# A change to a kernel

A Trainium2 kernel in Tile for eight cores. Each change is traced through the code before it is run; then its result is given, and at the end why.

## The inputs

From the reference program:

~~~python
kernel_name = 'mk_flamingo_gated_d1_seqx_r4_15021d'
~~~

The reference program's inputs, by name, type and shape, before any split over the cores:

~~~text
x: bfloat16 [4, 512, 512]
ctx_2048: bfloat16 [4, 512, 512]
g_xattn: bfloat16 [1]
g_ffn: bfloat16 [1]
L0_ffn_gamma: bfloat16 [512]
L0_ffn_beta: bfloat16 [512]
L0_ffn_mu: bfloat16 [512, 16, 128]
L0_ffn_scale: bfloat16 [1]
L0_ffn_W1: bfloat16 [16, 512, 128]
L0_ffn_b1: bfloat16 [16, 128]
L0_ffn_W2: bfloat16 [16, 128, 512]
L0_ffn_b2: bfloat16 [16, 512]
~~~

## The kernel

This version passes the check below.

~~~python
import concourse.tile as tile
from concourse import mybir
from concourse.libnrt import (
    PhysicalAddress,
    get_dma_mask_from_physical,
    logical_to_physical_core_id,
)
from concourse.masks import make_identity
BF = mybir.dt.bfloat16
F32 = mybir.dt.float32
ALU = mybir.AluOpType
ACT = mybir.ActivationFunctionType
AX = mybir.AxisListType
ENG = mybir.EngineType
MESH = ("core_a", "core_b")
EPS = 1e-5
EXP_SAFE = 30.0
MAGIC_FLOOR = 24576.0
def input_shard_spec():
    return {
        "x": (MESH, "hbm", None),
        "ctx_2048": (MESH, "hbm", None),
        "L0_ffn_mu": (None, ("hbm",) + MESH, None),
        "L0_ffn_W1": ("hbm", None, None),
        "L0_ffn_b1": ("hbm", None),
        "L0_ffn_W2": ("hbm", None, None),
        "L0_ffn_b2": ("hbm", None),
    }
def route(arm, rank):
    chip = arm.logical - arm.logical % 8
    phys = logical_to_physical_core_id(chip + rank, arm.node_id_4)
    pa = PhysicalAddress.from_phys(phys)
    mask = get_dma_mask_from_physical(arm.pa.phys, phys)
    return dict(pid=pa.pnc, routing_id=pa.rid, dma_engine_mask=mask)
def fallback(tc, k):
    nc = tc.nc
    V, S, G, T = nc.vector, nc.scalar, nc.gpsimd, nc.tensor
    pp, ptp = k["pp"], k["ptp"]
    EA, EB, XW, W2, b2b, mu, ident = (k[n] for n in ("EA", "EB", "XW", "W2", "b2b", "mu", "ident"))
    hT, so, b1, x1 = (k[n] for n in ("hT", "so", "b1", "x1"))
    o = k["out"][:].rearrange("b n d -> (b n d)").rearrange("(r p t d) -> p r t d", r=8, p=128, t=2)
    with tc.sbuf_pool(name="fb", bufs=1) as fp:
        idf = fp.tile([128, 128], F32, name="idf")
        V.tensor_copy(idf[:], ident[:])
        L = fp.tile([128, 4, 1024], F32, name="L")
        nmx = fp.tile([128, 4], F32, name="nmx")
        sm = fp.tile([128, 4], F32, name="fsm")
        rns = [k["rn"][:, 0:1], k["rn"][:, 1:2], k["rnp"][:, 0:1], k["rnp"][:, 1:2]]
        for nt in range(4):
            for g in range(2):
                pl = pp.tile([128, 512], F32, name="fpl", tag="ps")
                for c in range(4):
                    T.matmul(pl[:], k["lhs"](nt, c), mu[:, 2 * g : 2 * g + 2, c], start=c == 0, stop=c == 3)
                V.tensor_scalar(L[:, nt, g * 512 : (g + 1) * 512], pl[:], rns[nt], None, ALU.mult)
            V.tensor_reduce(nmx[:, nt : nt + 1], L[:, nt], AX.X, ALU.max, negate=True)
            S.activation(EA[:, nt], L[:, nt], ACT.Exp, bias=nmx[:, nt : nt + 1], accum_out=sm[:, nt : nt + 1])
        for s in range(8):
            pt = ptp.tile([128, 512], BF, name="fpt", tag="pt")
            for nt in range(4):
                T.transpose(pt[:, nt * 128 : (nt + 1) * 128], EA[:, nt, s * 128 : (s + 1) * 128], ident[:])
            V.tensor_copy(EB[:, s], pt[:])
        for s in range(8):
            pl = pp.tile([128, 512], F32, name="fpl2", tag="ps")
            for nt in range(4):
                T.transpose(pl[:, nt * 128 : (nt + 1) * 128], L[:, nt, s * 128 : (s + 1) * 128], idf[:])
            cm = fp.tile([128, 1], F32, name=f"cm{s}")
            V.tensor_reduce(cm[:], pl[:], AX.X, ALU.max, negate=True)
            es = fp.tile([128, 512], BF, name=f"es{s}")
            S.activation(es[:], pl[:], ACT.Exp, bias=cm[:])
            pt = ptp.tile([128, 512], BF, name="fpt2", tag="pt")
            for nt in range(4):
                T.transpose(pt[:, nt * 128 : (nt + 1) * 128], es[:, nt * 128 : (nt + 1) * 128], ident[:])
            V.tensor_copy(EA[:, :, s * 128 : (s + 1) * 128], pt[:].rearrange("p (a b) -> p a b", b=128))
        for e in range(8):
            ph = pp.tile([128, 130], F32, name="fph", tag="ps")
            for nt in range(4):
                T.matmul(ph[:, 0:129], EA[:, nt, e * 128 : (e + 1) * 128], XW[:, nt, e, 0:129], start=nt == 0, stop=nt == 3)
            rc = fp.tile([128, 1], F32, name=f"rc{e}")
            V.reciprocal(rc[:], ph[:, 128:129])
            hs = fp.tile([128, 128], BF, name=f"fhs{e}")
            V.tensor_scalar(hs[:], ph[:, 0:128], rc[:], None, ALU.mult)
            pt = ptp.tile([128, 128], BF, name="fpt3", tag="pt")
            T.transpose(pt[:], hs[:], ident[:])
            S.activation(hT[:, e], pt[:], ACT.Gelu, bias=b1[:, e : e + 1])
            po = pp.tile([128, 512], F32, name="fpo", tag="ps")
            T.matmul(po[:], hT[:, e], W2[:, e], start=True, stop=True)
            V.tensor_tensor(so[:, e], po[:], b2b[:, e], ALU.add)
        pay = fp.tile([128, 2, 1028], F32, name="pay")
        for t in range(2):
            V.tensor_copy(pay[:, t, 0:512], x1[:, t])
            for q in range(2):
                nt = 2 * q + t
                pc = pp.tile([128, 512], F32, name="fpc", tag="ps")
                for s in range(8):
                    T.matmul(pc[:], EB[:, s, nt * 128 : (nt + 1) * 128], so[:, s], start=s == 0, stop=s == 7)
                V.tensor_copy(pay[:, t, 512 + 256 * q : 768 + 256 * q].bitcast(BF), pc[:])
                V.tensor_copy(pay[:, t, 1024 + 2 * q : 1025 + 2 * q], nmx[:, nt : nt + 1])
                V.tensor_copy(pay[:, t, 1025 + 2 * q : 1026 + 2 * q], sm[:, nt : nt + 1])
        allp = fp.tile([128, 8, 1028], F32, name="allp")
        w = fp.tile([128, 6], F32, name="w")
        for t in range(2):
            with tc.collective(replica_groups=[list(range(8))], shared_outs=[allp[:]], sems=1) as cc:
                n = cc.remote_dma_broadcast_einops(allp[:], pay[:, t], remote_sem=cc.sems[0], repeat="R p f -> S p R f")
                cc.wait_inc(cc.sems[0], n, acquire=[allp[:]])
            for r in range(8):
                sides = [(r, 0), (r ^ 1, 1)]
                st = [allp[:, a, 1024 + 2 * q : 1026 + 2 * q] for a, q in sides]
                V.tensor_tensor(w[:, 0:1], st[0][:, 0:1], st[1][:, 0:1], ALU.min)
                for i in range(2):
                    S.activation(w[:, 1 + i : 2 + i], st[i][:, 0:1], ACT.Exp, scale=-1.0, bias=w[:, 0:1])
                V.tensor_scalar(w[:, 3:4], st[0][:, 1:2], w[:, 1:2], None, ALU.mult)
                V.scalar_tensor_tensor(w[:, 4:5], st[1][:, 1:2], w[:, 2:3], w[:, 3:4], ALU.mult, ALU.add)
                V.reciprocal(w[:, 5:6], w[:, 4:5])
                V.tensor_scalar(w[:, 5:6], w[:, 5:6], k["th"][:, 1:2], None, ALU.mult)
                V.tensor_scalar(w[:, 1:3], w[:, 1:3], w[:, 5:6], None, ALU.mult)
                y = fp.tile([128, 512], BF, name=f"fy{r % 4}", tag=f"fy{r % 4}")
                x_ = allp[:, r, 0:512]
                for i, (a, q) in enumerate(sides):
                    u = allp[:, a, 512 + 256 * q : 768 + 256 * q].bitcast(BF)
                    V.scalar_tensor_tensor(x_ if i == 0 else y[:], u, w[:, 1 + i : 2 + i], x_, ALU.mult, ALU.add)
                G.dma_start(out=o[:, r, t], in_=y[:])
def kernel(tc: tile.TileContext, ins: dict, outs: list) -> None:
    nc = tc.nc
    x_d, ctx_d = ins["x"], ins["ctx_2048"]
    mu_d = ins["L0_ffn_mu"]
    out = outs[0]
    order = tc.manual_schedule(engines={ENG.PE, ENG.Activation, ENG.DVE, ENG.Pool})
    V, S, G, T = nc.vector, nc.scalar, nc.gpsimd, nc.tensor
    with (
        tc.sbuf_pool(name="const", bufs=1) as cp,
        tc.psum_pool(name="ps", bufs=5) as pp,
        tc.psum_pool(name="pt", bufs=3) as ptp,
    ):
        flag = cp.tile([1, 1], mybir.dt.int32, name="flag")
        x1 = cp.tile([128, 2, 512], F32, name="x1")
        rn = cp.tile([128, 2], F32, name="rn")
        b1 = cp.tile([128, 8], F32, name="b1")
        th = cp.tile([128, 2], F32, name="th")
        EA = cp.tile([128, 4, 1024], BF, name="EA")
        EB = cp.tile([128, 8, 512], BF, name="EB")
        hT = cp.tile([128, 8, 128], BF, name="hT")
        so = cp.tile([128, 8, 512], BF, name="so")
        with tc.sbuf_pool(name="wk", bufs=1) as wp, order:
            wTs = cp.tile([128, 4, 256], BF, name="wTs")
            wT = cp.tile([128, 2, 4, 256], BF, name="wT")
            e1s = cp.tile([128, 514], F32, name="e1s")
            e1r = cp.tile([128, 514], F32, name="e1r")
            snd = [cp.tile([128, 130], F32, name=f"snd{t}") for t in range(4)]
            rcv = [cp.tile([128, 130], F32, name=f"rcv{t}") for t in range(4)]
            yout = [cp.tile([128, 256], BF, name=f"yout{i}") for i in range(4)]
            gat = [cp.tile([128, 8, 256], BF, name=f"gat{i}") for i in range(4)]
            warm = wp.tile([128, 4], F32, name="warm")
            V.memset(warm[:], 0.0)
            ctx_sb = wp.tile([128, 2, 512], BF, name="ctx_sb")
            x_sb = cp.tile([128, 2, 512], BF, name="x_sb")
            cv = ctx_d[0].rearrange("(nb p) k -> p nb k", p=128)
            nc.sync.dma_start(out=ctx_sb[:, 0], in_=cv[:, 0])
            nc.scalar.dma_start(out=ctx_sb[:, 1], in_=cv[:, 1])
            nc.sync.dma_start(out=x_sb[:], in_=x_d[0].rearrange("(p t) d -> p t d", t=2))
            S.activation(warm[:, 0:1], warm[:, 1:2], ACT.Tanh)
            sc3 = cp.tile([128, 3], BF, name="sc3")
            for i, k in enumerate(("g_xattn", "g_ffn", "L0_ffn_scale")):
                G.dma_start(out=sc3[:, i : i + 1], in_=ins[k][:].partition_broadcast(128))
            mq = cp.tile([128, 4, 256], BF, name="mq")
            mu = cp.tile([128, 4, 4, 256], BF, name="mu")
            nc.sync.dma_start(out=mq[:], in_=mu_d[:].rearrange("(p c) e s -> p c (e s)", p=128))
            gam = cp.tile([128, 512], BF, name="gam")
            bet = cp.tile([128, 512], BF, name="bet")
            nc.sync.dma_start(out=gam[:], in_=ins["L0_ffn_gamma"][:].partition_broadcast(128))
            nc.sync.dma_start(out=bet[:], in_=ins["L0_ffn_beta"][:].partition_broadcast(128))
            b1r = wp.tile([8, 128], BF, name="b1r")
            nc.sync.dma_start(out=b1r[:], in_=ins["L0_ffn_b1"][:])
            W1 = cp.tile([128, 8, 4, 128], BF, name="W1")
            for g in range(2):
                eg = slice(4 * g, 4 * g + 4)
                nc.sync.dma_start(out=W1[:, eg], in_=ins["L0_ffn_W1"][eg].rearrange("e (p c) h -> p e c h", p=128))
            W2 = cp.tile([128, 8, 512], BF, name="W2")
            b2b = cp.tile([128, 8, 512], BF, name="b2b")
            ident = cp.tile([128, 128], BF, name="ident")
            make_identity(nc, ident[:])
            nhalf = cp.tile([128, 8], F32, name="nhalf")
            G.memset(nhalf[:], -0.5)
            ones = cp.tile([128, 128], BF, name="ones")
            G.memset(ones[:], 1.0)
            XW = cp.tile([128, 4, 8, 132], BF, name="XW")
            G.memset(XW[:, :, :, 128:129], 1.0)
            def rsqrt(o, i):
                G.tensor_tensor(o, i, nhalf[:, 0 : i.shape[-1]], ALU.pow)
            with tc.collective(
                replica_groups=[list(range(8))],
                shared_outs=[wT[:], mu[:], e1r[:]] + [t_[:] for t_ in rcv + gat],
                sems=12,
            ) as cc:
                amw = wp.tile([128, 8], BF, name="amw")
                for nb in range(2):
                    V.tensor_reduce(amw[:, 4 * nb : 4 * nb + 4], ctx_sb[:, nb].rearrange("p (b k) -> p b k", k=128), AX.X, ALU.max, apply_absolute_value=True)
                pa = ptp.tile([8, 128], BF, name="pa", tag="pt")
                T.transpose(pa[:], amw[:], ident[:])
                sm = wp.tile([128, 2], F32, name="sm")
                nm = wp.tile([128, 2], F32, name="nm")
                vs = wp.tile([128, 2], F32, name="vs")
                rs = wp.tile([128, 2], F32, name="rs")
                scr = wp.tile([128, 512], BF, name="scr")
                xc = wp.tile([128, 2, 512], F32, name="xc")
                xcb = xc[:].rearrange("p a (b k) -> p (a b) k", k=128)
                am = wp.tile([128, 8], F32, name="am")
                saf = wp.tile([128, 8], F32, name="saf")
                scx = wp.tile([128, 8], F32, name="scx")
                dqx = wp.tile([128, 8], F32, name="dqx")
                qx = wp.tile([128, 8, 128], F32, name="qx")
                px = wp.tile([128, 8, 128], F32, name="px")
                wx = wp.tile([128, 8, 128], F32, name="wx")
                rx = wp.tile([128, 8, 128], BF, name="rx")
                dgx = wp.tile([128, 8, 128], BF, name="dgx")
                xT = wp.tile([128, 4, 256], BF, name="xT")
                def x_sum(t):
                    S.activation(scr[:], x_sb[:, t], ACT.Copy, accum_out=sm[:, t : t + 1])
                def x_mean(t):
                    V.tensor_scalar(nm[:, t : t + 1], sm[:, t : t + 1], -1.0 / 512, None, ALU.mult)
                def x_center(t):
                    S.activation(xc[:, t], x_sb[:, t], ACT.Identity, bias=nm[:, t : t + 1])
                def x_var(t):
                    S.activation(scr[:], x_sb[:, t], ACT.Square, bias=nm[:, t : t + 1], accum_out=vs[:, t : t + 1])
                def x_rstd(t):
                    V.tensor_scalar(rs[:, t : t + 1], vs[:, t : t + 1], 1.0 / 512, EPS, ALU.mult, ALU.add)
                    rsqrt(rs[:, t : t + 1], rs[:, t : t + 1])
                def x_max(t):
                    sl = slice(t * 4, t * 4 + 4)
                    V.tensor_reduce(am[:, sl], xcb[:, sl], AX.X, ALU.max, apply_absolute_value=True)
                def x_scale(t):
                    sl = slice(t * 4, t * 4 + 4)
                    V.tensor_scalar(saf[:, sl], am[:, sl], rs[:, t : t + 1], 1e-4, ALU.mult, ALU.max)
                    V.reciprocal(scx[:, sl], saf[:, sl])
                    V.tensor_scalar(scx[:, sl], scx[:, sl], rs[:, t : t + 1], 448.0, ALU.mult, ALU.mult)
                    V.tensor_scalar(dqx[:, sl], saf[:, sl], 1.0 / 448.0, None, ALU.mult)
                def x_q(t):
                    sl = slice(t * 4, t * 4 + 4)
                    V.tensor_tensor(qx[:, sl], xcb[:, sl], scx[:, sl].unsqueeze(2).to_broadcast([128, 4, 128]), ALU.mult)
                def x_p(t):
                    sl = slice(t * 4, t * 4 + 4)
                    S.activation(px[:, sl], qx[:, sl], ACT.Abs, scale=1048576.0)
                def x_round_a(t):
                    sl = slice(t * 4, t * 4 + 4)
                    V.scalar_tensor_tensor(wx[:, sl], px[:, sl], MAGIC_FLOOR, qx[:, sl], ALU.max, ALU.add)
                def x_round_b(t):
                    sl = slice(t * 4, t * 4 + 4)
                    V.scalar_tensor_tensor(rx[:, sl], px[:, sl], MAGIC_FLOOR, wx[:, sl], ALU.max, ALU.subtract)
                def x_diag(t, lo=0, hi=4):
                    for i in range(t * 4 + lo, t * 4 + hi):
                        G.tensor_scalar(dgx[:, i], ident[:], dqx[:, i : i + 1], None, ALU.mult)
                def x_flip(t):
                    pt = pp.tile([128, 4, 128], F32, name="ptx", tag="ps")
                    for kb in range(4):
                        T.matmul(pt[:, kb], rx[:, t * 4 + kb], dgx[:, t * 4 + kb], start=True, stop=True)
                    S.activation(xT[:, :, t * 128 : (t + 1) * 128], pt[:], ACT.Copy)
                x_sum(0)
                musq = wp.tile([128, 4, 256], BF, name="musq")
                def mu_sq(*cs):
                    for c in cs:
                        G.tensor_tensor(musq[:, c], mq[:, c], mq[:, c], ALU.mult)
                mu_sq(0, 1)
                amc = wp.tile([8, 1], BF, name="amc")
                V.tensor_reduce(amc[:], pa[:], AX.X, ALU.max)
                pb = pp.tile([128, 8], F32, name="pb", tag="ps")
                T.matmul(pb[:], amc[:].to_broadcast([8, 128]), ident[0:8, 0:8], start=True, stop=True)
                x_mean(0)
                x_center(0)
                safw = wp.tile([128, 8], F32, name="safw")
                V.tensor_scalar(safw[:], pb[:], 1e-6, None, ALU.max)
                scw = wp.tile([128, 8], F32, name="scw")
                V.reciprocal(scw[:], safw[:])
                V.tensor_scalar(scw[:], scw[:], 448.0, None, ALU.mult)
                qw = wp.tile([128, 2, 512], F32, name="qw")
                pw = wp.tile([128, 2, 512], F32, name="pw")
                ww = wp.tile([128, 2, 512], F32, name="ww")
                rw = wp.tile([128, 2, 512], BF, name="rw")
                for kb in range(4):
                    sl = slice(kb * 128, (kb + 1) * 128)
                    V.tensor_scalar(qw[:, 0, sl], ctx_sb[:, 0, sl], scw[:, kb : kb + 1], None, ALU.mult)
                for kb in range(4):
                    sl = slice(kb * 128, (kb + 1) * 128)
                    S.activation(qw[:, 1, sl], ctx_sb[:, 1, sl], ACT.Copy, scale=scw[:, 4 + kb : 5 + kb])
                    if kb == 1:
                        S.activation(pw[:, 0], qw[:, 0], ACT.Abs, scale=1048576.0)
                S.activation(pw[:, 1], qw[:, 1], ACT.Abs, scale=1048576.0)
                S.activation(th[:], sc3[:, 0:2], ACT.Tanh)
                x_var(0)
                mu_sq(2, 3)
                x_max(0)
                dqw = wp.tile([128, 8], F32, name="dqw")
                pn = pp.tile([128, 2], F32, name="pn", tag="ps")
                rmu = wp.tile([128, 2], F32, name="rmu")
                ptw0 = ptp.tile([128, 4, 128], BF, name="ptw0", tag="pt")
                ptw1 = [pp.tile([128, 2, 128], BF, name=f"ptw1{h}", tag="ps") for h in range(2)]
                ptw = [[ptw0[:, kb] for kb in range(4)], [ptw1[kb // 2][:, kb % 2] for kb in range(4)]]
                wTv = wTs[:].rearrange("p a (b k) -> p a b k", k=128)
                def w_flip(nb):
                    for kb in range(4):
                        T.transpose(ptw[nb][kb], rw[:, nb, kb * 128 : (kb + 1) * 128], ident[:])
                def w_out(nb, lo, hi):
                    for kb in range(lo, hi):
                        S.activation(wTv[:, kb, nb], ptw[nb][kb], ACT.Copy, scale=dqw[:, 4 * nb + kb : 4 * nb + kb + 1])
                def keep_warm(n):
                    pw_ = pp.tile([128, 512], F32, name="pw_", tag="ps")
                    for i in range(n):
                        T.matmul(pw_[:], ident[:], x_sb[:, 0], start=i == 0, stop=i == n - 1)
                V.scalar_tensor_tensor(ww[:, 0], pw[:, 0], MAGIC_FLOOR, qw[:, 0], ALU.max, ALU.add)
                V.scalar_tensor_tensor(rw[:, 0], pw[:, 0], MAGIC_FLOOR, ww[:, 0], ALU.max, ALU.subtract)
                for s in range(2):
                    for c in range(4):
                        T.matmul(pn[:, s : s + 1], musq[:, c, s * 128 : (s + 1) * 128], ones[:, 0:1], start=c == 0, stop=c == 3)
                w_flip(0)
                V.tensor_scalar(rmu[:], pn[:], 1e-24, None, ALU.max)
                rsqrt(rmu[:], rmu[:])
                V.tensor_scalar(dqw[:], safw[:], th[:, 0:1], 1.0 / 448.0, ALU.mult, ALU.mult)
                V.scalar_tensor_tensor(ww[:, 1], pw[:, 1], MAGIC_FLOOR, qw[:, 1], ALU.max, ALU.add)
                w_out(0, 0, 4)
                x_rstd(0)
                V.scalar_tensor_tensor(rw[:, 1], pw[:, 1], MAGIC_FLOOR, ww[:, 1], ALU.max, ALU.subtract)
                w_flip(1)
                keep_warm(7)
                x_scale(0)
                x_diag(0, 0, 1)
                V.tensor_tensor(wTv[:, 0:2, 1], ptw1[0][:], dqw[:, 4:6].unsqueeze(2).to_broadcast([128, 2, 128]), ALU.mult)
                w_out(1, 2, 4)
                x_sum(1)
                for arm in tc.SwitchCoreId([ENG.Pool], n=128):
                    r = arm.logical % 8
                    for to in (r ^ 1, r):
                        cc.remote_dma(wT[:, r % 2], wTs[:], remote_sem=cc.sems[1], **route(arm, to))
                x_q(0)
                x_p(0)
                x_diag(0, 1, 4)
                x_mean(1)
                x_center(1)
                x_var(1)
                rhl = wp.tile([128, 2, 2], BF, name="rhl")
                V.tensor_copy(rhl[:, 0], rmu[:])
                V.tensor_tensor(rhl[:, 1], rmu[:], rhl[:, 0], ALU.subtract)
                x_round_a(0)
                x_round_b(0)
                x_rstd(1)
                rmb = wp.tile([128, 256], F32, name="rmb")
                pr = pp.tile([128, 2, 128], F32, name="pr", tag="ps")
                for j in range(2):
                    for k in range(2):
                        T.matmul(pr[:, j], rhl[:, k, j : j + 1].to_broadcast([128, 128]), ident[:], start=k == 0, stop=k == 1)
                S.activation(rmb[:], pr[:].rearrange("p a b -> p (a b)"), ACT.Copy)
                x_flip(0)
                keep_warm(2)
                for c in range(4):
                    G.tensor_tensor(mq[:, c], mq[:, c], rmb[:], ALU.mult)
                x_max(1)
                for arm in tc.SwitchCoreId([ENG.Pool], n=128):
                    r = arm.logical % 8
                    for to in (r ^ 4, r ^ 6, r ^ 2, r):
                        cc.remote_dma(mu[:, r // 2], mq[:], remote_sem=cc.sems[10], **route(arm, to))
                x_scale(1)
                x_q(1)
                x_p(1)
                x_diag(1, 0, 2)
                cc.wait_inc(cc.sems[1], 32, acquire=[wT[:]])
                st2 = wp.tile([128, 2, 6], F32, name="st2")
                mv2 = wp.tile([128, 2, 2], F32, name="mv2")
                r2 = wp.tile([128, 2], F32, name="r2")
                ssq = wp.tile([128, 2], F32, name="ssq")
                junk = wp.tile([128, 512], BF, name="junk")
                xg = wp.tile([128, 2, 512], F32, name="xg")
                xl = cp.tile([128, 2, 512], BF, name="xl")
                e1v = e1s[:, 0:512].bitcast(BF).rearrange("p (c n) -> p c n", c=4)
                pms = {}
                def attend(t):
                    pm = pp.tile([128, 512], F32, name="pm", tag="ps")
                    pms[t] = pm
                    T.matmul(pm[:], ident[:], x_sb[:, t], start=True, stop=False)
                    for kb in range(4):
                        T.matmul(pm[:], xT[:, kb, t * 128 : (t + 1) * 128], wT[:, :, kb], start=False, stop=kb == 3)
                def ln_a(t):
                    pm = pms[t]
                    V.bn_stats(st2[:, t], pm[:])
                    V.bn_aggr(mv2[:, t], st2[:, t])
                    V.tensor_scalar(r2[:, t : t + 1], mv2[:, t, 1:2], 1.0 + EPS, EPS * EPS, ALU.mult, ALU.add)
                    rsqrt(r2[:, t : t + 1], r2[:, t : t + 1])
                    V.scalar_tensor_tensor(xg[:, t], pm[:], mv2[:, t, 0:1], gam[:], ALU.subtract, ALU.mult)
                    S.activation(x1[:, t], pm[:], ACT.Copy)
                def ln_b(t):
                    V.scalar_tensor_tensor(xl[:, t], xg[:, t], r2[:, t : t + 1], bet[:], ALU.mult, ALU.add)
                    if t == 0:
                        x_round_a(1)
                        x_round_b(1)
                    pt = ptp.tile([128, 4, 128], BF, name="ptn", tag="pt")
                    for c in range(4):
                        T.transpose(pt[:, c], xl[:, t, c::4], ident[:])
                    if t == 0:
                        S.activation(e1v[:, :, 0:128], pt[:], ACT.Copy)
                    else:
                        V.tensor_copy(e1v[:, :, 128:256], pt[:])
                    S.activation(junk[:], xl[:, t], ACT.Square, accum_out=ssq[:, t : t + 1])
                def ln_c(t):
                    V.tensor_scalar(rn[:, t : t + 1], ssq[:, t : t + 1], 1e-24, None, ALU.max)
                    rsqrt(rn[:, t : t + 1], rn[:, t : t + 1])
                    V.tensor_scalar(rn[:, t : t + 1], rn[:, t : t + 1], sc3[:, 2:3], None, ALU.mult)
                attend(0)
                keep_warm(13)
                late = wT[:, 0, 0, 0:1]
                V.tensor_copy(W2[:, 0, 0:1], late)
                V.tensor_copy(b2b[:, 0, 0:1], late)
                nc.sync.dma_start(out=W2[:], in_=ins["L0_ffn_W2"][:].rearrange("e p d -> p e d"))
                nc.sync.dma_start(out=b2b[:], in_=ins["L0_ffn_b2"][:].partition_broadcast(128))
                ln_a(0)
                x_diag(1, 2, 4)
                ln_b(0)
                pb1 = ptp.tile([128, 8], BF, name="pb1", tag="pt")
                T.transpose(pb1[:], b1r[:], ident[0:8, 0:8])
                rsum2 = wp.tile([128, 4, 2], F32, name="rsum2")
                rsum = cp.tile([128, 4], F32, name="rsum")
                e1w = e1r[:, 0:512].bitcast(BF).rearrange("p (c n) -> p c n", c=4)
                rnp = e1r[:, 512:514]
                def lhs(nt, c):
                    return (e1v, e1w)[nt // 2][:, c, (nt % 2) * 128 : (nt % 2 + 1) * 128]
                def proj(nt, gs=(0, 1)):
                    for g in gs:
                        px_ = pp.tile([128, 4, 128], F32, name="pxw", tag="ps")
                        for c in range(4):
                            T.matmul(px_[:], lhs(nt, c), W1[:, g * 4 : g * 4 + 4, c], start=c == 0, stop=c == 3)
                        o_ = XW[:, nt, g * 4 : g * 4 + 4, 0:128]
                        if g == 1 or nt < 2:
                            S.activation(o_, px_[:], ACT.Copy)
                        else:
                            V.tensor_copy(o_, px_[:])
                def logits(nt, midway=None):
                    sc = rn[:, nt : nt + 1] if nt < 2 else rnp[:, nt - 2 : nt - 1]
                    for g in range(2):
                        pl = pp.tile([128, 512], F32, name="pl", tag="ps")
                        for c in range(4):
                            T.matmul(pl[:], lhs(nt, c), mu[:, 2 * g : 2 * g + 2, c], start=c == 0, stop=c == 3)
                            if g == 1 and c == 1 and midway:
                                midway()
                        S.activation(EA[:, nt, g * 512 : (g + 1) * 512], pl[:], ACT.Exp, scale=sc, accum_out=rsum2[:, nt, g : g + 1])
                def flip(s):
                    pt = ptp.tile([128, 512], BF, name="ptE", tag="pt")
                    for nt in range(4):
                        T.transpose(pt[:, nt * 128 : (nt + 1) * 128], EA[:, nt, s * 128 : (s + 1) * 128], ident[:])
                    if s in (2, 3, 4, 5):
                        S.activation(EB[:, s], pt[:], ACT.Copy)
                    else:
                        V.tensor_copy(EB[:, s], pt[:])
                x_flip(1)
                proj(0, (0,))
                attend(1)
                ln_c(0)
                proj(0, (1,))
                ln_a(1)
                cc.wait_inc(cc.sems[10], 48, acquire=[mu[:]])
                logits(0, lambda: ln_b(1))
                ln_c(1)
                V.tensor_copy(e1s[:, 512:514], rn[:])
                for arm in tc.SwitchCoreId([ENG.Pool], n=128):
                    r = arm.logical % 8
                    cc.remote_dma(e1r[:], e1s[:], remote_sem=cc.sems[0], **route(arm, r ^ 1))
                V.tensor_copy(b1[:], pb1[:])
                sq = wp.tile([1, 1], F32, name="sq")
                V.tensor_tensor(sq[:], sc3[0:1, 2:3], sc3[0:1, 2:3], ALU.mult)
                V.tensor_scalar(flag[:], sq[:], EXP_SAFE * EXP_SAFE, None, ALU.is_gt)
                proj(1)
                logits(1)
                cc.wait_inc(cc.sems[0], 16, acquire=[e1r[:]])
                logits(2)
                logits(3)
                S.activation(warm[:, 2:3], warm[:, 1:2], ACT.Gelu)
                V.tensor_tensor(rsum[:], rsum2[:, :, 0], rsum2[:, :, 1], ALU.add)
                V.tensor_copy(snd[0][:, 128:130], rsum[:, 2:4])
                hs = wp.tile([128, 8, 128], BF, name="hs")
                rcs = wp.tile([128, 8], F32, name="rcs")
                def hid_a(k):
                    ph = pp.tile([128, 2, 130], F32, name="ph", tag="ps")
                    for j in range(2):
                        e = 2 * k + j
                        for nt in range(4):
                            T.matmul(ph[:, j, 0:129], EA[:, nt, e * 128 : (e + 1) * 128], XW[:, nt, e, 0:129], start=nt == 0, stop=nt == 3)
                    V.reciprocal(rcs[:, 2 * k : 2 * k + 2], ph[:, :, 128])
                    for j in range(2):
                        e = 2 * k + j
                        V.tensor_scalar(hs[:, e], ph[:, j, 0:128], rcs[:, e : e + 1], None, ALU.mult)
                def hid_b(k):
                    pt = ptp.tile([128, 2, 128], BF, name="pth", tag="pt")
                    for j in range(2):
                        e = 2 * k + j
                        T.transpose(pt[:, j], hs[:, e], ident[:])
                    for j in range(2):
                        e = 2 * k + j
                        S.activation(hT[:, e], pt[:, j], ACT.Gelu, bias=b1[:, e : e + 1])
                def slot_out(e):
                    po = pp.tile([128, 512], F32, name="po", tag="ps")
                    T.matmul(po[:], hT[:, e], W2[:, e], start=True, stop=True)
                    if e in (1, 3, 5):
                        S.activation(so[:, e], po[:], ACT.Copy)
                        G.tensor_tensor(so[:, e], so[:, e], b2b[:, e], ALU.add)
                    else:
                        V.tensor_tensor(so[:, e], po[:], b2b[:, e], ALU.add)
                proj(2, (0,))
                proj(3, (0,))
                flip(0)
                flip(1)
                hid_a(0)
                hid_a(1)
                proj(2, (1,))
                hid_b(0)
                proj(3, (1,))
                hid_b(1)
                flip(2)
                flip(3)
                slot_out(1)
                hid_a(2)
                slot_out(0)
                hid_a(3)
                flip(4)
                flip(5)
                slot_out(3)
                hid_b(2)
                slot_out(2)
                flip(6)
                hid_b(3)
                flip(7)
                slot_out(5)
                slot_out(4)
                slot_out(6)
                slot_out(7)
                def combine(nt, lo=0, hi=512):
                    pc = pp.tile([128, hi - lo], F32, name="pc", tag="ps")
                    for s in range(8):
                        T.matmul(pc[:], EB[:, s, nt * 128 : (nt + 1) * 128], so[:, s, lo:hi], start=s == 0, stop=s == 7)
                    return pc
                den = wp.tile([128, 2], F32, name="den")
                z = wp.tile([128, 2, 512], F32, name="z")
                o = out[:].rearrange("b n d -> (b n d)").rearrange("(r p t d) -> p r t d", r=8, p=128, t=2)
                def send(dst, srcs, sem, local, arm, to):
                    way = route(arm, to)
                    cc.remote_dma(dst, srcs, remote_sem=cc.sems[sem], local_sem=cc.sems[local], **way)
                    return bin(way["dma_engine_mask"]).count("1")
                def give(i):
                    pc = combine(2 + i // 2, (i % 2) * 256, (i % 2) * 256 + 256)
                    S.activation(snd[i][:, 0:128].bitcast(BF), pc[:], ACT.Copy)
                    n = 130 if i == 0 else 128
                    for arm in tc.SwitchCoreId([ENG.Pool], n=128):
                        r = arm.logical % 8
                        cc.remote_dma(rcv[i][:, 0:n], snd[i][:, 0:n], remote_sem=cc.sems[2 + i], **route(arm, r ^ 1))
                def take(i):
                    t, sl = i // 2, slice((i % 2) * 256, (i % 2) * 256 + 256)
                    cc.wait_inc(cc.sems[2 + i], 16, acquire=[rcv[i][:]])
                    if i == 0:
                        V.tensor_tensor(den[:], rsum[:, 0:2], rcv[0][:, 128:130], ALU.add)
                        V.reciprocal(den[:], den[:])
                        V.tensor_scalar(den[:], den[:], th[:, 1:2], None, ALU.mult)
                    V.scalar_tensor_tensor(z[:, t, sl], rcv[i][:, 0:128].bitcast(BF), den[:, t : t + 1], x1[:, t, sl], ALU.mult, ALU.add)
                def finish(i):
                    t, sl = i // 2, slice((i % 2) * 256, (i % 2) * 256 + 256)
                    pc = combine(t, sl.start, sl.stop)
                    V.scalar_tensor_tensor(yout[i][:], pc[:], den[:, t : t + 1], z[:, t, sl], ALU.mult, ALU.add)
                def ship(*js):
                    for arm in tc.SwitchCoreId([ENG.Pool], n=128):
                        r = arm.logical % 8
                        if r:
                            for i in js:
                                send(gat[i][:, r], yout[i][:], 6 + i, 11, arm, 0)
                give(0)
                give(1)
                give(2)
                take(0)
                finish(0)
                take(1)
                finish(1)
                ship(0, 1)
                give(3)
                take(2)
                finish(2)
                take(3)
                finish(3)
                for arm in tc.SwitchCoreId([ENG.Pool, ENG.SP], n=128):
                    r = arm.logical % 8
                    for i in range(4):
                        part = o[:, :, i // 2, (i % 2) * 256 : (i % 2) * 256 + 256]
                        if r == 0:
                            nc.sync.dma_start(out=part[:, 0], in_=yout[i][:])
                            cc.wait_inc(cc.sems[6 + i], 3 * 16 + 4 * 8, acquire=[gat[i][:]])
                            nc.sync.dma_start(out=part[:, 1:8], in_=gat[i][:, 1:8])
                        elif i >= 2:
                            n = send(gat[i][:, r], yout[i][:], 6 + i, 11, arm, 0)
                    if r:
                        cc.wait_inc(cc.sems[11], 4 * n, acquire_for_writing=[y_[:] for y_ in yout])
        big = nc.values_load(flag[0:1, 0:1], engines=[ENG.PE, ENG.Activation, ENG.DVE, ENG.Pool], min_val=0, max_val=1)
        with tc.If(big > 0):
            fallback(tc, locals())
~~~

## The check

Each version is built for the chip and then run in the instruction-level simulator with its race detector on. The run must end, and the outputs must be finite and agree with the reference within bounds. A version can fail by a data race, a semaphore race, a deadlock, NaN or inf, wrong values, a read of memory that it has not written, or a refusal by the build. The simulator fills memory that was never written with NaN and refuses most reads of bytes that still belong to an earlier tile. Tile gives a tile its slot at its first write; tiles of one tag take their slots in the order in which the code first writes them, while other ready work may be reordered; a deadlock over slots is found when the kernel is built. The race detector takes semaphore waits and drains, with what follows from them, as order. Queue order serves between TensorE's matmuls and transposes, except in the row-tile case below; on another engine it does not order a compute instruction's write after an earlier compute instruction's read, whatever the distance. It also counts as data races, when nothing orders them, two engines on one PSUM bank and 32-partition quadrant, reads included; two matmuls from different row tiles of one tiling mode into one bank and quadrant; and two Pool instructions in which different Q7 cores both read or both write the same 16 partitions, the cores being counted from each operand's start partition. A wait on an engine's compute instruction covers its earlier compute instructions. Most reads of SBUF or PSUM bytes last written under another tensor's name are refused, padding included.

## Change 1, to the kernel above

~~~diff
--- before.py
+++ after.py
@@ -254,6 +254,7 @@
                         T.matmul(pt[:, kb], rx[:, t * 4 + kb], dgx[:, t * 4 + kb], start=True, stop=True)
                     S.activation(xT[:, :, t * 128 : (t + 1) * 128], pt[:], ACT.Copy)
                 x_sum(0)
+                x_sum(1)
                 musq = wp.tile([128, 4, 256], BF, name="musq")
                 def mu_sq(*cs):
                     for c in cs:
@@ -264,6 +265,7 @@
                 pb = pp.tile([128, 8], F32, name="pb", tag="ps")
                 T.matmul(pb[:], amc[:].to_broadcast([8, 128]), ident[0:8, 0:8], start=True, stop=True)
                 x_mean(0)
+                x_mean(1)
                 x_center(0)
                 safw = wp.tile([128, 8], F32, name="safw")
                 V.tensor_scalar(safw[:], pb[:], 1e-6, None, ALU.max)
@@ -318,12 +320,12 @@
                 x_rstd(0)
                 V.scalar_tensor_tensor(rw[:, 1], pw[:, 1], MAGIC_FLOOR, ww[:, 1], ALU.max, ALU.subtract)
                 w_flip(1)
-                keep_warm(7)
+                keep_warm(4)
                 x_scale(0)
                 x_diag(0, 0, 1)
                 V.tensor_tensor(wTv[:, 0:2, 1], ptw1[0][:], dqw[:, 4:6].unsqueeze(2).to_broadcast([128, 2, 128]), ALU.mult)
                 w_out(1, 2, 4)
-                x_sum(1)
+                x_center(1)
                 for arm in tc.SwitchCoreId([ENG.Pool], n=128):
                     r = arm.logical % 8
                     for to in (r ^ 1, r):
@@ -331,23 +333,22 @@
                 x_q(0)
                 x_p(0)
                 x_diag(0, 1, 4)
-                x_mean(1)
-                x_center(1)
-                x_var(1)
                 rhl = wp.tile([128, 2, 2], BF, name="rhl")
                 V.tensor_copy(rhl[:, 0], rmu[:])
                 V.tensor_tensor(rhl[:, 1], rmu[:], rhl[:, 0], ALU.subtract)
                 x_round_a(0)
+                x_rstd(1)
                 x_round_b(0)
-                x_rstd(1)
                 rmb = wp.tile([128, 256], F32, name="rmb")
                 pr = pp.tile([128, 2, 128], F32, name="pr", tag="ps")
                 for j in range(2):
                     for k in range(2):
                         T.matmul(pr[:, j], rhl[:, k, j : j + 1].to_broadcast([128, 128]), ident[:], start=k == 0, stop=k == 1)
                 S.activation(rmb[:], pr[:].rearrange("p a b -> p (a b)"), ACT.Copy)
+                x_var(1)
+                keep_warm(2)
                 x_flip(0)
-                keep_warm(2)
+                keep_warm(1)
                 for c in range(4):
                     G.tensor_tensor(mq[:, c], mq[:, c], rmb[:], ALU.mult)
                 x_max(1)
@@ -386,7 +387,6 @@
                 def ln_b(t):
                     V.scalar_tensor_tensor(xl[:, t], xg[:, t], r2[:, t : t + 1], bet[:], ALU.mult, ALU.add)
                     if t == 0:
-                        x_round_a(1)
                         x_round_b(1)
                     pt = ptp.tile([128, 4, 128], BF, name="ptn", tag="pt")
                     for c in range(4):
@@ -395,8 +395,8 @@
                         S.activation(e1v[:, :, 0:128], pt[:], ACT.Copy)
                     else:
                         V.tensor_copy(e1v[:, :, 128:256], pt[:])
+                def ln_c(t):
                     S.activation(junk[:], xl[:, t], ACT.Square, accum_out=ssq[:, t : t + 1])
-                def ln_c(t):
                     V.tensor_scalar(rn[:, t : t + 1], ssq[:, t : t + 1], 1e-24, None, ALU.max)
                     rsqrt(rn[:, t : t + 1], rn[:, t : t + 1])
                     V.tensor_scalar(rn[:, t : t + 1], rn[:, t : t + 1], sc3[:, 2:3], None, ALU.mult)
@@ -407,6 +407,7 @@
                 V.tensor_copy(b2b[:, 0, 0:1], late)
                 nc.sync.dma_start(out=W2[:], in_=ins["L0_ffn_W2"][:].rearrange("e p d -> p e d"))
                 nc.sync.dma_start(out=b2b[:], in_=ins["L0_ffn_b2"][:].partition_broadcast(128))
+                x_round_a(1)
                 ln_a(0)
                 x_diag(1, 2, 4)
                 ln_b(0)
~~~

### Trace

1. Hunks in order.
   - `x_sum(1)` follows `x_sum(0)`: ACT, `scr`, `sm[:, 1:2]`.
   - `x_mean(1)` follows `x_mean(0)`: DVE, `nm[:, 1:2]`.
   - `keep_warm(7)` becomes 4: PE, tag `ps`.
   - The late `x_sum(1)` is replaced by `x_center(1)`: ACT, `xc[:, 1]`.
   - The old trio `x_mean(1)`, `x_center(1)`, `x_var(1)` leaves its place. `x_rstd(1)` goes between `x_round_a(0)` and `x_round_b(0)`. `x_var(1)` goes after the `rmb` copy. A new `keep_warm(2)` stands before `x_flip(0)`, and the one after it drops to 1.
   - `x_round_a(1)` moves from `ln_b(0)` to before `ln_a(0)`: DVE, `wx[:, 4:8]`.
   - The `Square` into `ssq` moves from `ln_b` to `ln_c`.

2. Early sum and mean. `x_sum(1)` writes `sm[:, 1:2]` from `x_sb[:, 1]`, which the one `x_sb` DMA fills. `x_mean(1)` reads that column later in the code. Both sums write `scr` on ACT, and Tile tracks this write after write. The chain `sm` → `nm` → `x_center(1)` has its writers before its readers.

3. `scr` is also the throwaway output of `x_var(0)` and `x_var(1)`. Nothing reads it, and the order among its writers is Tile's, so it carries no value.

4. Slots of tag `ps`, five buffers. First writes run: `pb`, `pn`, `ptw10`, `ptw11`, `pw_` (4 matmuls), `pr`, the new `pw_`, `ptx`, `pw_`, `pm`. `pr` can take the slot of `pb`; its readers are `safw` and nothing after. The new `pw_` can take that of `pn`, whose reader is `rmu[:]`, earlier. `ptx` can take that of `ptw10`, read by the `V.tensor_tensor` on `wTv[:, 0:2, 1]`. The next `pw_` can take that of `ptw11`, read by `w_out(1, 2, 4)`. All these readers precede in the code, so no slot cycle arises here. The `start`/`stop` flags follow `n`, so n=1 sets both.

5. Does `x_rstd(1)` still find its input? It runs `V.tensor_scalar(rs[:, t : t + 1], vs[:, t : t + 1], 1.0 / 512, EPS, ...)`, reading `vs[:, 1:2]`. The only writer of that column is `x_var(1)`, through `accum_out=vs[:, t : t + 1]`. `x_var(0)` fills `vs[:, 0:1]` only. No memset of `vs` exists.

6. Order of the two in the new text: `x_round_a(0)`, `x_rstd(1)`, `x_round_b(0)`, the `pr` matmuls, the `rmb` copy, `x_var(1)`. The read therefore comes before the write in the traced program. Dependencies follow the code's order, so Tile sees `x_var(1)` as a later write that must wait for the read. No edge makes DVE wait for ACT's accumulation. DVE and ACT are moreover both in `manual_schedule`, and even free reordering could not turn that write-after-read round.

7. Is the column written otherwise, by an earlier tile? `vs` comes from pool `wk` with `bufs=1` under its own name, and its first write is `x_var(0)`, so the slot exists and the build can place it. Column 1 of that [128, 2] fp32 tile has not been written when DVE reads it. The simulator holds NaN there.

8. What follows if the read is let through: `rs[:, 1]` = NaN × 1/512 + EPS = NaN, and `rsqrt` keeps it NaN. In `x_scale(1)`, `saf` might drop the NaN in its `ALU.max`, but `scx` is multiplied by `rs[:, 1:2]` again and becomes NaN. `qx[:, 4:8]` becomes NaN, then `rx`, `xT` and `pm` for t=1. So a correct result is not reachable.

9. `x_round_a(1)` earlier: `qx` and `px` for blocks 4 to 7 are written by `x_q(1)` and `x_p(1)` before `cc.wait_inc(cc.sems[1], 32, ...)`, so its inputs precede it. `x_round_b(1)` still follows in `ln_b(0)`, and `x_flip(1)` comes later.

10. The `Square` in `ln_c`: `xl[:, t]` is written in `ln_b(t)`, and each `ln_c(t)` follows its `ln_b(t)`. `ssq` is written directly above its reader `rn`. The `rn` copy into `e1s[:, 512:514]` stays after `ln_c(1)`. This closes.

11. Semaphores: no `wait_inc` or `remote_dma` line changes. The moves carry no waits away apart from those that Tile derives.

12. Weighing: the swapped pair `x_rstd(1)` / `x_var(1)` is certain on every schedule and on every core. It should be met early, before `x_scale(1)`. The first thing wrong is a read of `vs[:, 1:2]` that nothing has written; NaN downstream is its consequence, and the nearest alternative label. The forecast is a failure by reading unwritten memory.

Verdict before the run: it reads memory that it has not written, or goes out of bounds (chance of passing: 3 in 100).

### Result

The version read memory that it had not written, or went out of bounds.

~~~text
concourse.bass_interp.WorkerFailure: Worker process crashed during simulation: 1 (exit code 1), 2 (exit code 1), 3 (exit code 1), 4 (exit code 1), 5 (exit code 1), 6 (exit code 1), 7 (exit code 1), 8 (exit code 1)
Worker 1 raised RuntimeError: Attempt to read data for sbuf tensor vs_184 (id: 54) accessed memory that's uninitialized
(The other workers' errors are in this exception's `raised`, and on stderr.)
~~~

## Trying a fix

Steps 5 to 7 of the trace found this fault: the message names vs_184, the tile `vs`, as uninitialized on all eight workers. `x_rstd(1)` reads `vs[:, 1:2]` before `x_var(1)`, its only writer. The repair has to put that writer ahead of the read; moving `x_var(1)` up behind `x_center(1)` keeps the DVE order that the change chose.

~~~diff
--- before.py
+++ after.py
@@ -327,4 +327,5 @@
                 w_out(1, 2, 4)
                 x_center(1)
+                x_var(1)
                 for arm in tc.SwitchCoreId([ENG.Pool], n=128):
                     r = arm.logical % 8
@@ -346,5 +347,4 @@
                         T.matmul(pr[:, j], rhl[:, k, j : j + 1].to_broadcast([128, 128]), ident[:], start=k == 0, stop=k == 1)
                 S.activation(rmb[:], pr[:].rearrange("p a b -> p (a b)"), ACT.Copy)
-                x_var(1)
                 keep_warm(2)
                 x_flip(0)
~~~

With `x_var(1)` behind `x_center(1)`, its input `nm[:, 1:2]` is written and `vs[:, 1:2]` is filled before `x_rstd(1)` reads it. ACT waits only for earlier work, so no cycle arises. No tile is added, and the `ps` tiles are first written in the same order as before, each old reader standing before the next first write. The other moves keep writers ahead of readers. The remaining risk is a second fault that the early stop hid. Chance of passing: 90 in 100.

The patched version passed the check.

The run confirms that a written variance lets the version pass; it was not run on a chip. "On all eight workers" overreads the message: it gives only worker 1's error, and the other seven appear with exit code 1. The patch cures the fault and gives up the place of `x_var(1)` behind the `rmb` copy: `x_p(0)` and that copy now follow it on ACT. Moving `x_rstd(1)` below `x_var(1)`, still ahead of `x_scale(1)`, would be another repair by the same rule.

## Why change 1 failed

The deciding rule is that Tile derives its dependencies from the accesses in the code's order: a reader placed ahead of its sole writer gets no wait on it, and the writer waits for the reader instead. In the passing kernel `x_var(1)` stood before `x_rstd(1)`, and Tile supplied the semaphore.

A chip would be harmed too (not run): DVE would take leftover SBUF bytes as the variance, so the rows of `t` = 1 would be scaled wrongly.

The trace in hindsight. Steps 5 to 7 decided it. The run stopped on the read itself, so the downstream NaN of step 8 was never reached.

The order of first writes in step 4 recounts, and the patch leaves it as it was: `pb`, `pn`, two `ptw1`, `pw_`, then `pr`, `pw_`, `ptx`, `pw_`, `pm`.

The pass of the patched version, which keeps the moved `x_sum(1)`, `x_mean(1)`, `x_center(1)`, `x_round_a(1)` and `Square`, bears out steps 2, 9 and 10 for the check, with all of them run together.

To carry over. When instructions, or calls to helper functions that issue them, are reordered, list for each moved one the part of the tile it reads and the instruction that writes that very part, and check that the writer still stands first in the code; Tile orders accesses by that text and cannot turn a read before its write round.
